# A small VectorE block transpose of the first gathered rows, with its own buffer and semaphore, added to the embedding kernel's start-up

A Trainium2 kernel in raw Bass, reviewed for correctness before it was run.

## The reference

~~~python
import numpy as np
import jax
import jax.numpy as jnp
def _softmax(x, axis=-1):
    return jax.nn.softmax(x, axis=axis)
def _gelu(x):
    return jax.nn.gelu(x, approximate=True)
def _silu(x):
    return jax.nn.silu(x)
def _sigmoid(x):
    return jax.nn.sigmoid(x)
def _layernorm(x, axis=-1, eps=1e-05):
    m = jnp.mean(x, axis=axis, keepdims=True)
    v = jnp.var(x, axis=axis, keepdims=True)
    return (x - m) / jnp.sqrt(v + eps)
def _scatter_add(tgt, idx, src, axis=0):
    return tgt.at[idx].add(src)
def _segment_sum(src, seg, n):
    return jax.ops.segment_sum(src, seg, n)
kernel_name = 'mk_dlrm_tower_d1_rec_r8_2b71e3'
def setup_inputs(seed: int=0):
    np.random.seed(seed)
    _w = jnp.asarray
    def _rec_inputs():
        import jax
        import jax.numpy as jnp
        _tk = jax.random.key(seed)
        ids = jnp.stack([jax.random.randint(jax.random.fold_in(_tk, 200 + f), (2048,), 0, v, jnp.int32) for f, v in enumerate([1000, 1000, 125000, 1250, 1000, 12500, 12500, 12500, 1000, 1000, 1000, 12500, 1000, 1250, 12500, 12500, 1000, 1250, 12500, 1000, 12500, 1000, 12500, 1250, 1000, 1000])], axis=1)
        tbl_0 = 0.05 * jax.random.normal(jax.random.fold_in(_tk, 500 + 0), (1000, 128), jnp.float32)
        tbl_1 = 0.05 * jax.random.normal(jax.random.fold_in(_tk, 500 + 1), (1000, 128), jnp.float32)
        tbl_2 = 0.05 * jax.random.normal(jax.random.fold_in(_tk, 500 + 2), (125000, 128), jnp.float32)
        tbl_3 = 0.05 * jax.random.normal(jax.random.fold_in(_tk, 500 + 3), (1250, 128), jnp.float32)
        tbl_4 = 0.05 * jax.random.normal(jax.random.fold_in(_tk, 500 + 4), (1000, 128), jnp.float32)
        tbl_5 = 0.05 * jax.random.normal(jax.random.fold_in(_tk, 500 + 5), (12500, 128), jnp.float32)
        tbl_6 = 0.05 * jax.random.normal(jax.random.fold_in(_tk, 500 + 6), (12500, 128), jnp.float32)
        tbl_7 = 0.05 * jax.random.normal(jax.random.fold_in(_tk, 500 + 7), (12500, 128), jnp.float32)
        tbl_8 = 0.05 * jax.random.normal(jax.random.fold_in(_tk, 500 + 8), (1000, 128), jnp.float32)
        tbl_9 = 0.05 * jax.random.normal(jax.random.fold_in(_tk, 500 + 9), (1000, 128), jnp.float32)
        tbl_10 = 0.05 * jax.random.normal(jax.random.fold_in(_tk, 500 + 10), (1000, 128), jnp.float32)
        tbl_11 = 0.05 * jax.random.normal(jax.random.fold_in(_tk, 500 + 11), (12500, 128), jnp.float32)
        tbl_12 = 0.05 * jax.random.normal(jax.random.fold_in(_tk, 500 + 12), (1000, 128), jnp.float32)
        tbl_13 = 0.05 * jax.random.normal(jax.random.fold_in(_tk, 500 + 13), (1250, 128), jnp.float32)
        tbl_14 = 0.05 * jax.random.normal(jax.random.fold_in(_tk, 500 + 14), (12500, 128), jnp.float32)
        tbl_15 = 0.05 * jax.random.normal(jax.random.fold_in(_tk, 500 + 15), (12500, 128), jnp.float32)
        tbl_16 = 0.05 * jax.random.normal(jax.random.fold_in(_tk, 500 + 16), (1000, 128), jnp.float32)
        tbl_17 = 0.05 * jax.random.normal(jax.random.fold_in(_tk, 500 + 17), (1250, 128), jnp.float32)
        tbl_18 = 0.05 * jax.random.normal(jax.random.fold_in(_tk, 500 + 18), (12500, 128), jnp.float32)
        tbl_19 = 0.05 * jax.random.normal(jax.random.fold_in(_tk, 500 + 19), (1000, 128), jnp.float32)
        tbl_20 = 0.05 * jax.random.normal(jax.random.fold_in(_tk, 500 + 20), (12500, 128), jnp.float32)
        tbl_21 = 0.05 * jax.random.normal(jax.random.fold_in(_tk, 500 + 21), (1000, 128), jnp.float32)
        tbl_22 = 0.05 * jax.random.normal(jax.random.fold_in(_tk, 500 + 22), (12500, 128), jnp.float32)
        tbl_23 = 0.05 * jax.random.normal(jax.random.fold_in(_tk, 500 + 23), (1250, 128), jnp.float32)
        tbl_24 = 0.05 * jax.random.normal(jax.random.fold_in(_tk, 500 + 24), (1000, 128), jnp.float32)
        tbl_25 = 0.05 * jax.random.normal(jax.random.fold_in(_tk, 500 + 25), (1000, 128), jnp.float32)
        _rk = jax.random.fold_in(_tk, 7)
        r_dense_features = -0.000520686 + 1.00062 * jax.random.normal(jax.random.fold_in(_rk, 101), (2048, 128), jnp.float32)
        W_top1 = 0.0405887 * jax.random.normal(jax.random.fold_in(_tk, 801), (607, 512), jnp.float32)
        W_top2 = 0.0441942 * jax.random.normal(jax.random.fold_in(_tk, 802), (512, 256), jnp.float32)
        W_top3 = 0.0625 * jax.random.normal(jax.random.fold_in(_tk, 803), (256, 1), jnp.float32)
        b_top1 = jnp.zeros((512,), jnp.float32)
        b_top2 = jnp.zeros((256,), jnp.float32)
        return (r_dense_features, ids, tbl_0, tbl_1, tbl_2, tbl_3, tbl_4, tbl_5, tbl_6, tbl_7, tbl_8, tbl_9, tbl_10, tbl_11, tbl_12, tbl_13, tbl_14, tbl_15, tbl_16, tbl_17, tbl_18, tbl_19, tbl_20, tbl_21, tbl_22, tbl_23, tbl_24, tbl_25, W_top1, b_top1, W_top2, b_top2, W_top3)
    r_dense_features, ids, tbl_0, tbl_1, tbl_2, tbl_3, tbl_4, tbl_5, tbl_6, tbl_7, tbl_8, tbl_9, tbl_10, tbl_11, tbl_12, tbl_13, tbl_14, tbl_15, tbl_16, tbl_17, tbl_18, tbl_19, tbl_20, tbl_21, tbl_22, tbl_23, tbl_24, tbl_25, W_top1, b_top1, W_top2, b_top2, W_top3 = _rec_inputs()
    def _L0_rec_setup():
        import jax, jax.numpy as jnp
        import numpy as np
        B, F, D = (2048, 26, 128)
        key = jax.random.key(seed)
        k1, k2 = jax.random.split(key)
        dense_features = jax.random.normal(k1, (B, D), dtype=jnp.float32)
        sparse_values = jax.random.normal(k2, (B, F, D), dtype=jnp.float32)
        return {'dense_features': dense_features, 'sparse_values': sparse_values}
    _L0_rec_all = _L0_rec_setup()
    _L0_rec_in = {k: v for k, v in _L0_rec_all.items() if k in ()}
    del _L0_rec_all
    return {'r_dense_features': r_dense_features, 'ids': ids, 'tbl_0': tbl_0, 'tbl_1': tbl_1, 'tbl_2': tbl_2, 'tbl_3': tbl_3, 'tbl_4': tbl_4, 'tbl_5': tbl_5, 'tbl_6': tbl_6, 'tbl_7': tbl_7, 'tbl_8': tbl_8, 'tbl_9': tbl_9, 'tbl_10': tbl_10, 'tbl_11': tbl_11, 'tbl_12': tbl_12, 'tbl_13': tbl_13, 'tbl_14': tbl_14, 'tbl_15': tbl_15, 'tbl_16': tbl_16, 'tbl_17': tbl_17, 'tbl_18': tbl_18, 'tbl_19': tbl_19, 'tbl_20': tbl_20, 'tbl_21': tbl_21, 'tbl_22': tbl_22, 'tbl_23': tbl_23, 'tbl_24': tbl_24, 'tbl_25': tbl_25, 'W_top1': W_top1, 'b_top1': b_top1, 'W_top2': W_top2, 'b_top2': b_top2, 'W_top3': W_top3}
def reference(r_dense_features, ids, tbl_0, tbl_1, tbl_2, tbl_3, tbl_4, tbl_5, tbl_6, tbl_7, tbl_8, tbl_9, tbl_10, tbl_11, tbl_12, tbl_13, tbl_14, tbl_15, tbl_16, tbl_17, tbl_18, tbl_19, tbl_20, tbl_21, tbl_22, tbl_23, tbl_24, tbl_25, W_top1, b_top1, W_top2, b_top2, W_top3):
    import jax
    import jax.numpy as jnp
    def _L0_rec_ref(dense_features, sparse_values):
        import jax, jax.numpy as jnp
        import numpy as np
        B, F, D = (2048, 26, 128)
        sd = jnp.einsum('bfd,bd->bf', sparse_values, dense_features)
        ss = jnp.einsum('bfd,bgd->bfg', sparse_values, sparse_values)
        iu, ju = jnp.triu_indices(F, k=1)
        pairs = ss[:, iu, ju]
        return jnp.concatenate([dense_features, sd, pairs], axis=1)
    e = jnp.stack([tbl_0[ids[:, 0]], tbl_1[ids[:, 1]], tbl_2[ids[:, 2]], tbl_3[ids[:, 3]], tbl_4[ids[:, 4]], tbl_5[ids[:, 5]], tbl_6[ids[:, 6]], tbl_7[ids[:, 7]], tbl_8[ids[:, 8]], tbl_9[ids[:, 9]], tbl_10[ids[:, 10]], tbl_11[ids[:, 11]], tbl_12[ids[:, 12]], tbl_13[ids[:, 13]], tbl_14[ids[:, 14]], tbl_15[ids[:, 15]], tbl_16[ids[:, 16]], tbl_17[ids[:, 17]], tbl_18[ids[:, 18]], tbl_19[ids[:, 19]], tbl_20[ids[:, 20]], tbl_21[ids[:, 21]], tbl_22[ids[:, 22]], tbl_23[ids[:, 23]], tbl_24[ids[:, 24]], tbl_25[ids[:, 25]]], axis=1)
    z = _L0_rec_ref(r_dense_features, e)
    z = z.reshape(z.shape[0], -1)
    h = jnp.concatenate([z, r_dense_features], axis=1)
    h = jnp.maximum(h @ W_top1 + b_top1, 0.0)
    h = jnp.maximum(h @ W_top2 + b_top2, 0.0)
    y = h @ W_top3
    return y
_drawn_inputs = setup_inputs
def setup_inputs(seed=0):
    import zlib
    import numpy as np
    out = dict(_drawn_inputs(seed))
    spreads = {'b_top1': (0.0, 0.1), 'b_top2': (0.0, 0.1)}
    factors = {}
    for name, (base, spread) in spreads.items():
        noise = np.random.default_rng([zlib.crc32(name.encode()), seed]).standard_normal(out[name].shape)
        drawn = base * np.exp(spread * noise) if base else spread * noise
        out[name] = jnp.asarray(drawn.astype(out[name].dtype))
    for name, factor in factors.items():
        out[name] = (out[name] * factor).astype(out[name].dtype)
    return out
~~~

## The kernel before

This version passed the check below.

~~~python
import concourse.bass as bass
from concourse import mybir
from concourse.alu_op_type import AluOpType as ALU
from contextlib import ExitStack
import itertools
B, F, D = 2048, 26, 128
ROWS = [1000, 1000, 125000, 1250, 1000, 12500, 12500, 12500, 1000, 1000, 1000, 12500, 1000,
        1250, 12500, 12500, 1000, 1250, 12500, 1000, 12500, 1000, 12500, 1250, 1000, 1000]
N1, N2 = 512, 256
P = 128
NF = F + 1
SMALL = min(ROWS)
LOOKUPS = (12, 11, 11, 11)
NO = min(LOOKUPS)
ONEHOT = [f for f in range(F) if ROWS[f] == SMALL][:max(LOOKUPS)]
GATHERED = [f for f in range(F) if f not in ONEHOT]
CH = 256
TILES = CH // P
NCH = B // CH
BOTH = 2 * CH
NPAIR = NCH // 2
Q = 4
NI = NF
QS = CH // Q
PACK = 2
TILE = P // (Q // PACK)
ALONE = len(GATHERED) // 2
UNITS = 2 * ALONE + 1
UNIT = [GATHERED[2 * u:2 * u + 2] for u in range(ALONE)]
ODD = ONEHOT[NO]
RING = 6
RPP = 8
TP = SMALL // RPP
PARTS = 4
PROWS = RPP // PARTS
PLACES = 3
IDSLOTS = 6
RAWS = 8
GPU = 8
GUNITS = QS // GPU
NJ = NF - 1
PAIRS = NF * (NF - 1) // 2
DIST = NF // 2
ZC = -(-PAIRS // P)
ZR = PAIRS // ZC
ZI = ZR // DIST
LAYER2 = 4
FIRST = ("i0 s0 i1 s1 l0 c0 i2 s2 l1 c1 i3 s3 r0 l2 c2 i4 s4 r1 l3 c3 i5 s5 r2 l4 c4 s6 i6 r3 l5 c5 s7 i7 r4 "
         "l6 c6 s8 i8 r5 l7 c7 s9 i9 r6 f l8 c8 s10 i10 l9 c9 s11 i11 r8 l10 c10 r9 j0 l11 c11 e0 e1 e2 e3 r10 j1 "
         "e4 e5 g j2 e6 e7 r11 j3 j4 j5")
SECOND = ("l0 q12 l1 q13 q14 d0 d1 d2 d3 d4 d5 d6 c0 d7 c1 o0 r0 o1 o2 r1 o3 r2 o4 "
          "l2 c2 r3 i6 l3 c3 r4 i7 l4 c4 r5 i8 l5 c5 i9 l6 c6 r6 i10 l7 c7 r7 f l8 c8 r8 l9 c9 r9 l10 c10 r10 "
          "j0 m0 g m1 e0 e1 r11 e2 e3 e4 e5 e6 e7 r12 m2 j1 m3 r13 j2 j3 m4 r14 j4 j5")
LEAD = "l0 l1 r0 o0 o1 r1 d0 d1 d2 d3 d4 d5 d6 c0 d7 c1 r2 o2 r3 o3 o4 r4 "
THIRD = (LEAD + "l2 c2 l3 c3 r5 i6 l4 c4 r6 i7 l5 c5 i8 r7 f l6 c6 i9 l7 c7 r8 i10 l8 c8 r9 l9 c9 l10 c10 r10 "
         "j0 m0 g m1 r11 e0 e1 e2 e3 r12 e4 e5 e6 e7 r13 m2 j1 m3 r14 j2 j3 m4 j4 j5")
LAST = (LEAD + "l2 c2 l3 c3 r5 i6 l4 c4 r6 i7 l5 c5 i8 r7 f l6 c6 i9 l7 c7 r8 i10 l8 c8 r9 l9 c9 r10 g l10 c10 r11 "
        "m0 m1 r12 e0 e1 e2 e3 r13 e4 e5 e6 e7 r14")
TAIL = "k2 d0 d1 d2 d3 d4 d5 d6 d7 k3 k4 o0 o1 o2 o3 o4 m0 m1 m2 m3 m4"
ORDER = [FIRST, SECOND, THIRD, LAST, TAIL]
WEIGHT_DMAS = ZC + 6
DMA = 16
def steps(order):
    return [(step[0], int(step[1:] or 0)) for step in order.split()]
def looked(j):
    return sum(LOOKUPS[:j])
def unit_no(j, u):
    return UNITS * j - (j > 0) + u - (j == 0 and u > ALONE)
def pair(row):
    i, d = divmod(row, DIST)
    if i == NF - 1:
        return NJ - DIST + d, NF - 1
    i, j = divmod(i * (NJ + 1) + d + 1, NJ)
    return min(i, j), max(i, j)
assert sorted(pair(row) for row in range(PAIRS)) == [(a, b) for a in range(NF) for b in range(a + 1, NF)]
Z_DMAS = ZC + 2
def dlrm_tower(nc, dense_t, dense_f, idx, ids_t, tables, w1, b1, w2, b2, w3, y):
    fp32, fp32r, i32, i16 = mybir.dt.float32, mybir.dt.float32r, mybir.dt.int32, mybir.dt.int16
    ACT = mybir.ActivationFunctionType
    dots_dram = nc.dram_tensor("dots_scratch", (2, NI * (NJ + 1), CH), fp32, kind="Internal").ap()
    ctx = ExitStack()
    with ctx:
        def sb(name, shape, dt):
            return ctx.enter_context(nc.sbuf_tensor(name, shape, dt))
        def ps(name, shape, dt):
            return ctx.enter_context(nc.psum_tensor(name, shape, dt))
        def sem(name):
            return ctx.enter_context(nc.semaphore(name))
        feat = sb("feat", [P, 2, CH, NF], fp32)
        table_hi = sb("table_hi", [P, NO + 1, RPP * D], fp32r)
        table_lo = sb("table_lo", [P, NO + 1, RPP * D], fp32r)
        onehot = sb("onehot", [P, PLACES, PROWS, BOTH], fp32r)
        ids_bc = sb("ids_bc", [P, IDSLOTS, BOTH], i16)
        rows = sb("rows", [P, RING, 2, TILES, D], fp32)
        dense_sb = sb("dense_sb", [P, CH], fp32)
        idx_sb = sb("idx_sb", [P, 2, UNITS * 2 * TILES], i32)
        dots = sb("dots", [P, PACK * NJ * QS], fp32)
        zt = sb("zt", [P, ZC + 1, CH], fp32)
        w1_sb = sb("w1_sb", [P, ZC + 1, N1], fp32)
        w2_sb = sb("w2_sb", [P, N1 // P, N2], fp32)
        w3_sb = sb("w3_sb", [P, N2], fp32)
        b1_sb = sb("b1_sb", [P, N1 // P], fp32)
        b2_sb = sb("b2_sb", [P, N2], fp32)
        h1 = sb("h1", [P, N1 // P, CH], fp32)
        h2 = sb("h2", [P, TILES, N2], fp32)
        y_sb = sb("y_sb", [P, B // P], fp32)
        row_i = sb("row_i", [P, 1], i32)
        row_f = sb("row_f", [P, 1], fp32)
        ident = sb("ident", [P, P], fp32)
        diag = h1[:, 2, 0:P].bitcast(i32)
        w1_dense2 = h1[:, 0:2, :].rearrange("p a b -> p (a b)")
        def raw_table(u):
            slot = u % RAWS
            if slot < 3:
                return dots[:, slot * RPP * D:(slot + 1) * RPP * D]
            if slot == 3:
                return zt[:].rearrange("p c b -> p (c b)")
            if slot == 4:
                return h1[:].rearrange("p c b -> p (c b)")
            if slot == 7:
                return w2_sb[:].rearrange("p c n -> p (c n)")
            return w1_sb[:, 2 * (slot - 5):2 * (slot - 4), :].rearrange("p c n -> p (c n)")
        tr_ps = ps("tr_ps", [P, 2, 2, CH], fp32)
        oh_ps = ps("oh_ps", [P, 2, BOTH], fp32)
        dot_ps = ps("dot_ps", [P, 2, 512], fp32)
        mlp_ps = ps("mlp_ps", [P, 2, 512], fp32)
        idx_loaded = [sem(f"idx_loaded{p}") for p in range(2)]
        ids_loaded = [sem(f"ids_loaded{s}") for s in range(IDSLOTS)]
        rows_loaded = [sem(f"rows_loaded{s}") for s in range(RING)]
        dense_loaded = sem("dense_loaded")
        table_loaded = [sem(f"table_loaded{u}") for u in range(NO + 1)]
        dense_out = sem("dense_out")
        weights_loaded = sem("weights_loaded")
        iotas_made = sem("iotas_made")
        ids_shifted = sem("ids_shifted")
        row_f_made = sem("row_f_made")
        ident_made = sem("ident_made")
        hi_made = sem("hi_made")
        lo_made = sem("lo_made")
        w1_summed = sem("w1_summed")
        onehot_made = sem("onehot_made")
        onehot_read = sem("onehot_read")
        transposed = sem("transposed")
        transposed_out = sem("transposed_out")
        looked_up_out = sem("looked_up_out")
        dots_done = sem("dots_done")
        dots_out_act = sem("dots_out_act")
        dots_out_dve = sem("dots_out_dve")
        dots_stored = sem("dots_stored")
        z_loaded = [sem(f"z_loaded{p}") for p in range(2)]
        l1_done = sem("l1_done")
        h1_made = sem("h1_made")
        l2_done = sem("l2_done")
        h2_made = sem("h2_made")
        y_made = sem("y_made")
        y_stored = sem("y_stored")
        def onehot_part(m, part):
            return onehot[0:TP, (PARTS * m + part) % PLACES]
        def feat_view(par, fs):
            v = feat[:, par].rearrange("p b f -> p f b")
            return v[:, fs[0] + 1:fs[-1] + 2:max(fs[-1] - fs[0], 1)]
        def unit_view(u):
            if u == ALONE:
                return feat[:, :, :, ODD + 1]
            return feat_view(int(u > ALONE), UNIT[u % (ALONE + 1)])
        def spare(a, b):
            return feat[:, 0].rearrange("p b f -> p (b f)")[:, a:b]
        def z_of(n):
            if n >= NCH - 2:
                z = n - (NCH - 2)
                return spare(z * (ZC + 1) * CH, (z + 1) * (ZC + 1) * CH).rearrange("p (c b) -> p c b", b=CH)
            return zt[:]
        def dots_of(n):
            if n == NCH - 1:
                return spare(2 * (ZC + 1) * CH, 2 * (ZC + 1) * CH + PACK * NJ * QS)
            return dots[:]
        def dot_rows(t):
            return slice(TILE * t, TILE * t + PACK * NI)
        def dot_copy(n, v, t):
            dst = dots_of(n)[dot_rows(t)].rearrange("p (x g) -> p x g", g=QS)[:, :, v * GPU:(v + 1) * GPU]
            src = dot_ps[dot_rows(t), v % 2, 0:GPU * PACK * NJ].rearrange("p (g x) -> p x g", g=GPU)
            return dst, src
        block = ctx.enter_context(nc.Block())
        @block.sync
        def _(sp):
            def load_idx(j):
                if j >= 2:
                    sp.wait_ge(transposed, unit_no(j - 1, 0))
                sp.dma_start(idx_sb[:, j % 2, :], idx[j]).then_inc(idx_loaded[j % 2], DMA)
            def load_ids(m):
                if m >= IDSLOTS:
                    sp.wait_ge(onehot_made, PARTS * (m - IDSLOTS + 1))
                sp.dma_start(ids_bc[:, m % IDSLOTS, :], ids_t[m:m + 1, :].broadcast_to([P, BOTH])
                             ).then_inc(ids_loaded[m % IDSLOTS], DMA)
            def load_dense(n):
                if n:
                    sp.wait_ge(dense_out, n)
                sp.dma_start(dense_sb[:], dense_f[n]).then_inc(dense_loaded, DMA)
            def load_table(u):
                raw = raw_table(u)
                src = tables[ONEHOT[u]].rearrange("(r c) d -> r (c d)", c=RPP)
                if u >= RAWS:
                    sp.wait_ge(lo_made, u - RAWS + 1)
                if u == 4:
                    sp.wait_ge(ident_made, 1)
                sp.dma_start(raw[0:120], src[0:120]).then_inc(table_loaded[u], DMA)
                sp.dma_start(raw[120:TP], src[120:TP]).then_inc(table_loaded[u], DMA)
            def store_products(n):
                sp.wait_ge(dots_out_act, GUNITS * (n + 1))
                sp.wait_ge(dots_out_dve, GUNITS * (n + 1))
                products = dots_dram[n % 2, 0:NI * NJ, :].rearrange("(i j) b -> i j b", j=NJ)
                for q in range(Q):
                    row = TILE * (q // PACK) + NI * (q % PACK)
                    own = dots_of(n)[row:row + NI].rearrange("p (k j g) -> p k j g", k=PACK, j=NJ)
                    sp.dma_start(products[:, :, q * QS:(q + 1) * QS], own[:, q % PACK]).then_inc(dots_stored, DMA)
            def make_z(n):
                z = z_of(n)
                loaded = z_loaded[n % 2]
                if 0 < n < NCH - 2:
                    sp.wait_ge(l1_done, N1 // P * n)
                sp.dma_start(z[:, ZC, :], dense_t[n]).then_inc(loaded, DMA)
                sp.wait_ge(dots_stored, Q * DMA * (n + 1))
                for c in range(ZC):
                    i0, m = c * ZI, min(ZI, NF - 1 - c * ZI)
                    runs = dots_dram[n % 2, i0 * (NJ + 1) + 1:(i0 + m) * (NJ + 1) + 1, :]
                    sp.dma_start(z[0:m * DIST, c, :],
                                 runs.rearrange("(i d) b -> i d b", d=NJ + 1)[:, 0:DIST, :]
                                 ).then_inc(loaded, DMA)
                sp.dma_start(z[ZR - DIST:ZR, ZC - 1, :], dots_dram[n % 2, NI * NJ - DIST:NI * NJ, :]
                             ).then_inc(loaded, DMA)
            load_idx(0)
            for u in range(IDSLOTS):
                load_ids(u)
                load_table(u)
            for u in range(IDSLOTS, RAWS):
                load_table(u)
            load_dense(0)
            load_idx(1)
            for u in range(RAWS, NO + 1):
                load_table(u)
                load_ids(u - RAWS + IDSLOTS)
            for u in range(NO + 1 - RAWS + IDSLOTS, NO + 1):
                load_ids(u)
            load_dense(1)
            for u in range(3):
                load_ids(looked(1) + u)
            sp.wait_ge(lo_made, RAWS)
            for c in range(ZC):
                sp.dma_start(w1_sb[0:ZR, c, :], w1[D + c * ZR:D + (c + 1) * ZR, :]).then_inc(weights_loaded, DMA)
            sp.dma_start(w1_sb[:, ZC, :], w1[0:D, :]).then_inc(weights_loaded, DMA)
            sp.dma_start(w1_dense2, w1[D + PAIRS:, :]).then_inc(weights_loaded, DMA)
            sp.dma_start(w2_sb[:], w2.rearrange("(c p) n -> p c n", p=P)).then_inc(weights_loaded, DMA)
            sp.dma_start(w3_sb[:], w3.broadcast_to([P, N2])).then_inc(weights_loaded, DMA)
            sp.dma_start(b1_sb[:], b1).then_inc(weights_loaded, DMA)
            sp.dma_start(b2_sb[:], b2.broadcast_to([P, N2])).then_inc(weights_loaded, DMA)
            for j in range(NPAIR):
                n = 2 * j
                if j:
                    store_products(n - 1)
                    for u in range(IDSLOTS, NO - 2):
                        load_ids(looked(j) + u)
                    make_z(n - 1)
                    for u in range(NO - 2, NO):
                        load_ids(looked(j) + u)
                    load_dense(n + 1)
                if j < NPAIR - 1:
                    for u in range(0 if j else 3, IDSLOTS):
                        load_ids(looked(j + 1) + u)
                store_products(n)
                make_z(n)
                if j < NPAIR - 1:
                    load_dense(n + 2)
                if j < NPAIR - 2:
                    load_idx(j + 2)
            store_products(NCH - 1)
            make_z(NCH - 1)
            sp.wait_ge(y_made, TILES * NCH)
            sp.dma_start(y, y_sb[:]).then_inc(y_stored, DMA)
            sp.wait_ge(y_stored, DMA)
        @block.gpsimd
        def _(pool):
            nc.gpsimd.iota(row_i[:], [[1, 1]], base=0, channel_multiplier=-RPP)
            nc.gpsimd.iota(diag, [[1, P]], base=0, channel_multiplier=-1).then_inc(iotas_made, 1)
            for j, u in itertools.product(range(NPAIR), range(UNITS)):
                if j == 0 and u == ALONE:
                    continue
                i = unit_no(j, u)
                if u == 0:
                    pool.wait_ge(idx_loaded[j % 2], DMA * (j // 2 + 1))
                if i >= RING:
                    pool.wait_ge(transposed, i - RING + 1)
                for k in range(2):
                    f = ODD if u == ALONE else UNIT[u % (ALONE + 1)][k]
                    for t in range(TILES):
                        x = (2 * u + k) * TILES + t
                        nc.gpsimd.indirect_dma_start(
                            rows[:, i % RING, k, t, :], None, tables[f],
                            bass.IndirectOffsetOnAxis(ap=idx_sb[:, j % 2, x:x + 1], axis=0),
                        ).then_inc(rows_loaded[i % RING], DMA)
        @block.scalar
        def _(act):
            def split_hi(u):
                act.wait_ge(table_loaded[u], 2 * DMA)
                nc.scalar.activation(table_hi[0:TP, u, :], raw_table(u)[0:TP], ACT.Copy).then_inc(hi_made, 1)
            def shift_ids(m):
                act.wait_ge(ids_loaded[m % IDSLOTS], DMA * (m // IDSLOTS + 1))
                ids = ids_bc[:, m % IDSLOTS, :]
                nc.scalar.activation(ids, ids, ACT.Identity, bias=row_f[:, 0:1]).then_inc(ids_shifted, 1)
            def dense_to_feat(n):
                act.wait_ge(dense_loaded, DMA * (n + 1))
                nc.scalar.activation(feat_view(n % 2, [-1])[:, 0], dense_sb[:], ACT.Copy).then_inc(dense_out, 1)
            def transposed_to_feat(j, u):
                i = unit_no(j, u)
                act.wait_ge(transposed, i + 1)
                nc.scalar.activation(unit_view(u), tr_ps[:, i % 2], ACT.Copy).then_inc(transposed_out, 1)
            def looked_up_to_feat(j, u):
                m = looked(j) + u
                act.wait_ge(onehot_read, PARTS * (m + 1))
                if j:
                    act.wait_ge(dots_done, 2 * j * GUNITS)
                both = feat[:, :, :, ONEHOT[u] + 1]
                nc.scalar.activation(both, oh_ps[:, m % 2, :].rearrange("p (c b) -> p c b", c=2), ACT.Copy
                                     ).then_inc(looked_up_out, 1)
            def dots_to_sbuf(n, v):
                act.wait_ge(dots_done, n * GUNITS + v + 1)
                if v == 0 and 0 < n < NCH - 1:
                    act.wait_ge(dots_stored, Q * DMA * n)
                nc.scalar.activation(*dot_copy(n, v, 0), ACT.Copy).then_inc(dots_out_act, 1)
            def relu1(n, x):
                if n == 0 and x == 0:
                    act.wait_ge(weights_loaded, WEIGHT_DMAS * DMA)
                    act.wait_ge(w1_summed, 1)
                act.wait_ge(l1_done, n * (N1 // P) + x + 1)
                nc.scalar.activation(h1[:, x, :], mlp_ps[:, x % 2, 0:CH], ACT.Relu,
                                     bias=b1_sb[:, x:x + 1]).then_inc(h1_made, 1)
            act.wait_ge(iotas_made, 1)
            nc.scalar.activation(row_f[:], row_i[:], ACT.Copy).then_inc(row_f_made, 1)
            act.wait_ge(row_f_made, 1)
            for j in range(NPAIR + 1):
                n = 2 * j
                for kind, x in steps(ORDER[j]):
                    if kind == "i":
                        shift_ids(looked(j) + x)
                    if kind == "j":
                        shift_ids(looked(j + 1) + x)
                    if kind == "s":
                        split_hi(x)
                    if kind == "c":
                        looked_up_to_feat(j, x)
                    if kind == "r":
                        transposed_to_feat(j, x)
                    if kind == "q":
                        transposed_to_feat(j - 1, x)
                    if kind == "f":
                        dense_to_feat(n)
                    if kind == "g":
                        dense_to_feat(n + 1)
                    if kind == "d":
                        dots_to_sbuf(n - 1, x)
                    if kind == "e":
                        dots_to_sbuf(n, x)
                    if kind in "kom" and x < LAYER2:
                        relu1(n - 3 + "kom".index(kind), x)
        @block.vector
        def _(dve):
            dve.wait_ge(iotas_made, 1)
            nc.vector.tensor_scalar(ident[:], diag, 0.0, None, ALU.is_equal).then_inc(ident_made, 1)
            def split_lo(u):
                dve.wait_ge(hi_made, u + 1)
                nc.vector.tensor_tensor(table_lo[0:TP, u, :], raw_table(u)[0:TP],
                                        table_hi[0:TP, u, :].bitcast(fp32), ALU.subtract).then_inc(lo_made, 1)
            def make_part(m, part):
                if part == 0:
                    dve.wait_ge(ids_shifted, m + 1)
                if PARTS * m + part >= PLACES:
                    dve.wait_ge(onehot_read, PARTS * m + part + 1 - PLACES)
                for c in range(PROWS):
                    last = nc.vector.tensor_scalar(onehot_part(m, part)[:, c, :], ids_bc[0:TP, m % IDSLOTS, :],
                                                   float(part * PROWS + c), None, ALU.is_equal)
                last.then_inc(onehot_made, 1)
            def dots_to_sbuf(n):
                for v in range(GUNITS):
                    dve.wait_ge(dots_done, n * GUNITS + v + 1)
                    if v == 0 and 0 < n < NCH - 1:
                        dve.wait_ge(dots_stored, Q * DMA * n)
                    nc.vector.tensor_copy(*dot_copy(n, v, 1)).then_inc(dots_out_dve, 1)
            def layer3(n):
                if n:
                    dve.wait_ge(y_made, n * TILES)
                for t in range(TILES):
                    dve.wait_ge(l2_done, n * TILES + t + 1)
                    nc.vector.tensor_tensor(h2[:, t, :], mlp_ps[:, t, 0:N2], b2_sb[:], ALU.add).then_inc(h2_made, 1)
                for t in range(TILES):
                    dve.wait_ge(h2_made, n * TILES + t + 1)
                    nc.vector.scalar_tensor_tensor(h2[:, t, :], h2[:, t, :], 0.0, w3_sb[:], ALU.max, ALU.mult,
                                                   accum_out=y_sb[:, n * TILES + t:n * TILES + t + 1]
                                                   ).then_inc(y_made, 1)
            for u in range(NO + 1):
                split_lo(u)
                for part in range(PARTS):
                    make_part(u, part)
            dve.wait_ge(weights_loaded, WEIGHT_DMAS * DMA)
            nc.vector.tensor_tensor(w1_sb[:, ZC, :], w1_sb[:, ZC, :], w1_dense2, ALU.add).then_inc(w1_summed, 1)
            for j in range(NPAIR):
                n = 2 * j
                if j:
                    for i in range(PLACES, 2 * PARTS + PLACES):
                        make_part(looked(j) + i // PARTS, i % PARTS)
                    dots_to_sbuf(n - 1)
                    layer3(n - 2)
                    for i in range(2 * PARTS + PLACES, NO * PARTS):
                        make_part(looked(j) + i // PARTS, i % PARTS)
                if j < NPAIR - 1:
                    for i in range(PLACES):
                        make_part(looked(j + 1) + i // PARTS, i % PARTS)
                dots_to_sbuf(n)
                if 0 < j < NPAIR - 1:
                    layer3(n - 1)
            dots_to_sbuf(NCH - 1)
            for n in range(NCH - 3, NCH):
                layer3(n)
        @block.tensor
        def _(pe):
            def transposes(j, u):
                i = unit_no(j, u)
                pe.wait_ge(rows_loaded[i % RING], DMA * TILES * 2 * (i // RING + 1))
                if i == 0:
                    pe.wait_ge(ident_made, 1)
                if i >= 2:
                    pe.wait_ge(transposed_out, i - 1)
                for k in range(2):
                    for t in range(TILES):
                        last = nc.tensor.transpose(tr_ps[:, i % 2, k, t * P:(t + 1) * P], rows[:, i % RING, k, t, :],
                                                   ident[:])
                last.then_inc(transposed, 1)
            def lookup(j, u):
                m = looked(j) + u
                if j == 0:
                    pe.wait_ge(hi_made, u + 1)
                    pe.wait_ge(lo_made, u + 1)
                if m >= 2:
                    pe.wait_ge(looked_up_out, m - 1)
                for part in range(PARTS):
                    pe.wait_ge(onehot_made, PARTS * m + part + 1)
                    for table in (table_hi, table_lo):
                        for c in range(PROWS):
                            row = part * PROWS + c
                            last = nc.tensor.matmul(oh_ps[:, m % 2, :], table[0:TP, u, row * D:(row + 1) * D],
                                                    onehot_part(m, part)[:, c, :],
                                                    start=(table is table_hi and row == 0),
                                                    stop=(table is table_lo and row == RPP - 1))
                    last.then_inc(onehot_read, 1)
            def dot_products(n, v):
                if v == 0:
                    pe.wait_ge(transposed_out, unit_no(n // 2, UNITS if n % 2 else ALONE + (n > 0)))
                    pe.wait_ge(looked_up_out, looked(n // 2 + 1))
                    pe.wait_ge(dense_out, n + 1)
                if n or v >= 2:
                    pe.wait_ge(dots_out_act, n * GUNITS + v - 1)
                    pe.wait_ge(dots_out_dve, n * GUNITS + v - 1)
                for gi in range(GPU):
                    for t in range(Q // PACK):
                        b0 = Q * (v * GPU + gi) + PACK * t
                        batches = feat[:, n % 2, b0:b0 + PACK, :]
                        last = nc.tensor.matmul(dot_ps[dot_rows(t), v % 2, gi * PACK * NJ:(gi + 1) * PACK * NJ],
                                                batches.rearrange("p q f -> p (q f)"),
                                                batches[:, :, 0:NJ],
                                                start=True, stop=True)
                last.then_inc(dots_done, 1)
            def layer1(n, x):
                if x == 0:
                    pe.wait_ge(z_loaded[n % 2], DMA * Z_DMAS * (n // 2 + 1))
                    if n == 0:
                        pe.wait_ge(weights_loaded, WEIGHT_DMAS * DMA)
                        pe.wait_ge(w1_summed, 1)
                if x < 2 and n:
                    pe.wait_ge(h2_made, n * TILES - 1 + x)
                if x >= 2:
                    pe.wait_ge(h1_made, n * (N1 // P) + x - 1)
                for c in range(ZC + 1):
                    m = ZR if c < ZC else P
                    last = nc.tensor.matmul(mlp_ps[:, x % 2, 0:CH], w1_sb[0:m, c, x * P:(x + 1) * P],
                                            z_of(n)[0:m, c, :], start=(c == 0), stop=(c == ZC))
                last.then_inc(l1_done, 1)
            def layer2(n):
                for t in range(TILES):
                    for c in range(N1 // P):
                        if t == 0 and c in (0, N1 // P - 1):
                            pe.wait_ge(h1_made, (N1 // P) * (n + 1) - (c == 0))
                        last = nc.tensor.matmul(mlp_ps[:, t, 0:N2], h1[:, c, t * P:(t + 1) * P],
                                                w2_sb[:, c, :], start=(c == 0), stop=(c == N1 // P - 1))
                    last.then_inc(l2_done, 1)
            for j in range(NPAIR + 1):
                n = 2 * j
                for kind, x in steps(ORDER[j]):
                    if kind == "l":
                        lookup(j, x)
                    if kind == "r":
                        transposes(j, x)
                    if kind == "q":
                        transposes(j - 1, x)
                    if kind == "d":
                        dot_products(n - 1, x)
                    if kind == "e":
                        dot_products(n, x)
                    if kind in "kom" and x < LAYER2:
                        layer1(n - 3 + "kom".index(kind), x)
                    if kind in "kom" and x == LAYER2:
                        layer2(n - 3 + "kom".index(kind))
def kernel(**inputs):
    import numpy as np
    import concourse.bacc as bacc
    from concourse.bass_utils import run_bass_kernel_spmd
    nc = bacc.Bacc("TRN2", target_bir_lowering=False, num_devices=1, dynamic_dma_scratch_size=4096)
    ids = np.ascontiguousarray(inputs["ids"])
    dense = np.asarray(inputs["r_dense_features"])
    ids16 = ids.view(np.int16).reshape(B, F, -1)[:, :, 0]
    def grouped(a):
        return a.reshape(Q, QS, -1).transpose(1, 0, 2).reshape(CH, -1)
    def rows_of(n, fs):
        return grouped(ids[n * CH:(n + 1) * CH, fs]).reshape(TILES, P, -1).transpose(1, 2, 0).reshape(P, -1)
    idx = np.stack([np.concatenate([rows_of(n, GATHERED), rows_of(n, [ODD]), rows_of(n + 1, [ODD]),
                                    rows_of(n + 1, GATHERED)], 1) for n in range(0, NCH, 2)])
    looked_up = np.concatenate([np.concatenate([grouped(ids16[n * CH:(n + 1) * CH, ONEHOT[:LOOKUPS[n // 2]]]).T
                                                for n in (2 * j, 2 * j + 1)], 1) for j in range(NPAIR)])
    place = {ab: row for row, ab in enumerate((a, b) for a in range(NF) for b in range(a + 1, NF))}
    order = np.r_[0:D, [D + place[pair(row)] for row in range(PAIRS)], D + PAIRS:2 * D + PAIRS]
    arrays = {
        "dense_t": dense.reshape(NCH, CH, D).transpose(0, 2, 1),
        "dense_f": np.stack([grouped(dense[n * CH:(n + 1) * CH]).T for n in range(NCH)]),
        "idx": idx,
        "ids_t": looked_up,
    }
    for f in range(F):
        arrays[f"tbl_{f}"] = inputs[f"tbl_{f}"]
    arrays["W_top1"], arrays["W_top2"] = np.asarray(inputs["W_top1"])[order], inputs["W_top2"]
    arrays["b_top1"] = np.asarray(inputs["b_top1"]).reshape(-1, P).T
    for name in ("b_top2", "W_top3"):
        arrays[name] = np.asarray(inputs[name]).reshape(1, N2)
    arrays = {name: np.ascontiguousarray(a) for name, a in arrays.items()}
    aps = {name: nc.dram_tensor(name + "_dram", a.shape, mybir.dt.from_np(a.dtype), kind="ExternalInput").ap()
           for name, a in arrays.items()}
    y = nc.dram_tensor("y_dram", (P, B // P), mybir.dt.float32, kind="ExternalOutput").ap()
    dlrm_tower(nc, aps["dense_t"], aps["dense_f"], aps["idx"], aps["ids_t"], [aps[f"tbl_{f}"] for f in range(F)],
               aps["W_top1"], aps["b_top1"], aps["W_top2"], aps["b_top2"], aps["W_top3"], y)
    r = run_bass_kernel_spmd(nc, [{name + "_dram": a for name, a in arrays.items()}], core_ids=[0])
    return r.results[0]["y_dram"].T.reshape(B, 1)
~~~

## The change

The change adds a VectorE transpose that runs once, early in the kernel, on part of the first gathered embedding unit. VectorE waits until all four gathers into ring slot 0 have landed. It then transposes two 32×32 fp32 blocks from partitions 64–95 of `rows` into a small buffer `tst` on partitions 32–63 and raises `weights_x`. The lookup, dot-product and MLP pipeline is left as it was, so the step exercises the VectorE transpose path beside the existing TensorE one.

~~~diff
--- before.py
+++ after.py
@@ -104,8 +104,9 @@
         h1 = sb("h1", [P, N1 // P, CH], fp32)
         h2 = sb("h2", [P, TILES, N2], fp32)
         y_sb = sb("y_sb", [P, B // P], fp32)
         row_i = sb("row_i", [P, 1], i32)
+        tst = sb('tst', [P, 64], fp32)
         row_f = sb("row_f", [P, 1], fp32)
         ident = sb("ident", [P, P], fp32)
         diag = h1[:, 2, 0:P].bitcast(i32)
         w1_dense2 = h1[:, 0:2, :].rearrange("p a b -> p (a b)")
@@ -128,8 +129,9 @@
         ids_loaded = [sem(f"ids_loaded{s}") for s in range(IDSLOTS)]
         rows_loaded = [sem(f"rows_loaded{s}") for s in range(RING)]
         dense_loaded = sem("dense_loaded")
         table_loaded = [sem(f"table_loaded{u}") for u in range(NO + 1)]
+        weights_x = sem("weights_x")
         dense_out = sem("dense_out")
         weights_loaded = sem("weights_loaded")
         iotas_made = sem("iotas_made")
         ids_shifted = sem("ids_shifted")
@@ -364,8 +366,10 @@
         @block.vector
         def _(dve):
             dve.wait_ge(iotas_made, 1)
             nc.vector.tensor_scalar(ident[:], diag, 0.0, None, ALU.is_equal).then_inc(ident_made, 1)
+            dve.wait_ge(rows_loaded[0], 64)
+            nc.vector.transpose(tst[32:64].rearrange('p (x b) -> p x b', x=2), rows[64:96, 0, :, 0, 32:64]).then_inc(weights_x, 1)
             def split_lo(u):
                 dve.wait_ge(hi_made, u + 1)
                 nc.vector.tensor_tensor(table_lo[0:TP, u, :], raw_table(u)[0:TP],
                                         table_hi[0:TP, u, :].bitcast(fp32), ALU.subtract).then_inc(lo_made, 1)
~~~

## The check

The check is the build for the chip, then a run in the instruction-level simulator with its race detector on. The run must end, and the outputs must be finite and agree with the reference within bounds. The ways it can end:

A. it passes
B. a data race: two accesses to the same memory (SBUF, PSUM or DRAM) that nothing orders, a PSUM bank conflict among them
C. a semaphore race: a wait that different increments can meet, or an increment or clear that is not ordered with a wait and can change what the wait sees
D. deadlock or hang: instructions wait on each other for ever, whether the build finds the cycle, the simulator stops, or the run times out
E. NaN or inf turns up in an output or on the way
F. wrong values: finite, but they differ from the reference by more than the check allows
G. a read of memory that was never written or still holds another tile's data, or an access out of bounds
H. the build refuses the kernel: no space, an operand or instruction that the hardware rules do not allow, or a check of the builder such as low-precision accumulation
I. the chip stops the program with an error

## The review, before the run

**Ring slot 0 reused while VectorE reads it (highest risk).** The new instruction reads `rows[64:96, 0, :, 0, 32:64]`. The gather for unit 6 rewrites that slot after only `pool.wait_ge(transposed, i - RING + 1)`, which is `transposed >= 1`. `transposed` comes from TensorE, and `ident_made` is raised before the new read, so at first sight nothing holds the gather back.

The TensorE order closes this. In `FIRST`, TensorE runs `l0`, `l1`, then `r0`. `lookup(0, 0)` does `pe.wait_ge(lo_made, u + 1)`, and `lo_made` reaches 1 only in `split_lo(0)`, which follows the transpose in VectorE's queue.

The chain is: transpose, `split_lo(0)`, `l0`, `r0`, `transposed`, gather 6. It relies on VectorE completing in order. The passing version relies on the same thing: in `make_part` only the last of two compares carries `onehot_made`, yet SP reloads `ids_bc` on that count.

**Count on `rows_loaded[0]`.** Unit 0 issues 2 × `TILES` = 4 gathers at 16 each, which is 64. The new wait therefore needs all four, and both `k` blocks at `t = 0` have been written. The next increments on this semaphore come from unit 6, which is ordered after the wait by the same chain. TensorE's own wait on unit 0 is also 64. No ambiguous wait remains.

**Deadlock.** VectorE now stalls on a gather before `split_lo(0)`.
- The gather needs the two iotas and `idx_loaded[0]`.
- `load_idx(0)` is SP's first DMA and waits on nothing.
- Units 0 to 5 skip the `transposed` wait.
- SP's `load_table(4)` needs `ident_made`, which is raised before the new wait.

Nothing upstream of the 64 depends on later VectorE work.

**`tst` and `weights_x`.** `tst` is a separate allocation with one writer and no reader. `weights_x` is raised once and never waited on. About 54 semaphores are in use, against the 256 on the core, of which some are reserved.

**SBUF space.** Bytes per partition:
- `feat` 55296, and the two tables 98304 together
- `onehot` 12288, `ids_bc` 6144, `rows` 12288
- `dots` 13312, `zt` 4096, `w1_sb` 8192, `w2_sb` 4096, `h1` 4096, `h2` 2048
- the small ones: `dense_sb`, `w3_sb` and `b2_sb` at 1024 each, `ident` 512, `idx_sb` 480, `y_sb` 64, and a few scalars

The total is about 224.3 thousand bytes. The Trainium skill's SBUF page gives 224 KiB active, or 229376 bytes. Subtracting the 4096-byte scratch requested leaves 225280. Roughly 900 bytes were free and `tst` takes 256, so it fits with about 640 left. That is tight if there are reservations the code does not show.

**Shapes and operand rules.** Both sides are [32, 2, 32] fp32 in SBUF: `tst[32:64]` viewed with x=2, and a slice with `k` stride 256 and unit inner step. Each inner run is exactly 32, and the partition ranges start on quadrant boundaries (64 and 32). The skill's VectorE page says this transpose works in 32×32 blocks from SBUF to SBUF, which fits.

There is one SBUF input, so the hang rule about two inputs in different quadrants cannot apply. What the code does not settle is whether the builder and simulator take a three-dimensional pattern, 4-byte elements, and different input and output start partitions. This call deserves the least trust.

**Uninitialised data.** Slot 0 is fully gathered on all 128 partitions before the read. The table rows are finite, and a transpose does no arithmetic.

**Numerics.** No existing operand is written or redirected. `ident`, `diag` and the table splits are unchanged. The output depends on nothing in `tst`. VectorE merely starts its split and one-hot work later.

**PSUM.** The change does not touch PSUM.

Chances: A 75%, B 5%, C 1%, D 2%, E 1%, F 1%, G 2%, H 12%, I 1%.

Forecast: A

## The result

The version passed the check.

## An earlier try

An earlier version of this change failed with a data race:

~~~text
RaceCondition: Single-core race (core 0)
WRITE(feat) without proper synchronization with prior op WRITE(feat) which is DVE instruction #2, but this WRITE is only synchronized with DVE instructions through #0.
Prior Instruction I-1650 : DVE StreamTranspose wait:S[rows_loaded0]>=64 out=[dt.float32@feat_set+444098:[[13824, 32], [1, 2], [3456, 2], [27, 32]]] in=[dt.float32@rows_set+196640:[[3072, 32], [128, 4], [1, 32]]]  update:S[h2_made]++1
Current Instruction I-1651 : DVE StreamTranspose out=[dt.float32@feat_set+444098:[[13824, 32], [27, 32]]] in=[dt.float32@rows_set+196640:[[3072, 32], [1, 32]]]  update:S[h2_made]++1
~~~

From that version to this one:

~~~diff
--- before.py
+++ after.py
@@ -105,6 +105,7 @@
         h2 = sb("h2", [P, TILES, N2], fp32)
         y_sb = sb("y_sb", [P, B // P], fp32)
         row_i = sb("row_i", [P, 1], i32)
+        tst = sb('tst', [P, 64], fp32)
         row_f = sb("row_f", [P, 1], fp32)
         ident = sb("ident", [P, P], fp32)
         diag = h1[:, 2, 0:P].bitcast(i32)
@@ -129,6 +130,7 @@
         rows_loaded = [sem(f"rows_loaded{s}") for s in range(RING)]
         dense_loaded = sem("dense_loaded")
         table_loaded = [sem(f"table_loaded{u}") for u in range(NO + 1)]
+        weights_x = sem("weights_x")
         dense_out = sem("dense_out")
         weights_loaded = sem("weights_loaded")
         iotas_made = sem("iotas_made")
@@ -366,8 +368,7 @@
             dve.wait_ge(iotas_made, 1)
             nc.vector.tensor_scalar(ident[:], diag, 0.0, None, ALU.is_equal).then_inc(ident_made, 1)
             dve.wait_ge(rows_loaded[0], 64)
-            nc.vector.transpose(feat[32:64].rearrange("p a b f -> p f a b")[:, 2:4, 0, 0:256].rearrange("p f (a b) -> p f a b", a=2)[:, :, :, 64:96], rows[64:96, 0, :, :, 32:64]).then_inc(h2_made, 1)
-            nc.vector.transpose(feat[32:64].rearrange("p a b f -> p f a b")[:, 2, 0, 64:96], rows[64:96, 0, 0, 0, 32:64]).then_inc(h2_made, 1)
+            nc.vector.transpose(tst[32:64].rearrange('p (x b) -> p x b', x=2), rows[64:96, 0, :, 0, 32:64]).then_inc(weights_x, 1)
             def split_lo(u):
                 dve.wait_ge(hi_made, u + 1)
                 nc.vector.tensor_tensor(table_lo[0:TP, u, :], raw_table(u)[0:TP],
~~~

## Which parts matter

Each of these was run through the same check:

- the change without its part at lines 368 to 368 (from `def split_lo(u):`) of the kernel before: passed the check

## Why

**One writer.** The earlier try decides this place. It issued two VectorE transposes in a row into `feat`, with no wait between them. The message gives both outputs the same start, `feat_set+444098`. The second pattern, `[[13824, 32], [27, 32]]`, is the first block of the first pattern, so all of the second write lies inside the first.

The detector said the second write was "only synchronized with DVE instructions through #0", while the prior write was instruction #2. Issue order on one engine therefore did not count as order between two overlapping writes.

This version has one transpose, into `tst`, which no other instruction writes or reads. A second unwaited transpose over the same part of `tst` would be the same kind of pair (not run).

**Ring slot 0.** The read of `rows[64:96, 0, :, 0, 32:64]` must end before the gathers of unit 6 refill slot 0. The pool engine waits there for `transposed >= 1`.
- TensorE runs `l0`, `l1`, `r0` in the `FIRST` list, and `r0` makes that first increment.
- `lookup(0, 0)` holds `pe.wait_ge(lo_made, u + 1)`, and that increment comes from `split_lo(0)`, which stands after the transpose.

The link needs an increment by a later VectorE instruction to cover earlier ones. The passing kernel before already relies on that: in `make_part` only `last` raises `onehot_made`, yet TensorE reads the product of both compares. This does not conflict with the earlier try, where no wait on any increment stood between the two writes.

Moved below the whole `split_lo`/`make_part` loop, the read would lose this chain. `l0`, `l1` and `r0` could finish first, and unit 6 could overwrite the slot (not run).

**The count of 64.** Unit 0 issues four gathers of 16 each. The read takes `t = 0` for both `k`, which are the first and third gathers, so only the full total proves that both landed. The Trainium skill's page "DMA: Bandwidth & Descriptors" says a partial count does not show which bytes have arrived. A wait for 32 or 48 would have left the read exposed (not run). Unit 6 cannot add to this count early, by the same chain.

**The semaphore.** `weights_x` has one increment and no wait. The earlier try raised `h2_made` twice instead. That would have met `dve.wait_ge(h2_made, n * TILES + t + 1)` for both tiles of chunk 0 before `layer3` wrote `h2`, and TensorE's first waits on `h2_made` before `mlp_ps` was read. No run reported this: the shown message names only the `feat` race.

**Progress.** VectorE's new wait stands after `ident_made`, which SP needs before `load_table(4)`. The gathers need only the pool engine's iotas and `load_idx(0)`, SP's first DMA. Units 0 to 5 have no ring wait. Nothing they need comes from VectorE.

**Build and space.** The earlier message already shows `StreamTranspose` with fp32, several dimensions, input at partition 64 and output at partition 32 reaching the simulator. This version passed with a smaller pattern. `tst` adds 256 bytes per partition and fits.

**The run without the transpose part.** It also passed. The pass needs nothing from the transpose, and the two declarations alone are harmless.

**Not settled.** Nothing reads `tst`, so no run shows that the transposed values are the ones wanted. No run isolates the single ordering links; they are read from the code.

## On a chip

The check compares only `y`, so a chip run would still have to show what this fp32 transpose, with input at partition 64 and output at partition 32, writes into `tst`; the skill's VectorE page gives 32×32 blocks, SBUF to SBUF, and times only bf16. The hang rule on that page needs two SBUF tensor inputs in different quadrants, and this instruction has one.

## The review in hindsight

The forecast was right. Two steps decided it: the chain "transpose, `split_lo(0)`, `l0`, `r0`, `transposed`, gather 6", and the line "`tst` is a separate allocation with one writer and no reader". The second keeps this version clear of the pair of overlapping writes that the earlier try's message names.

The counts on `rows_loaded[0]`, the deadlock walk and the space total all hold. The doubt about pattern, element size and start partitions was a fair one from the code alone; the build accepted them.

One phrase is easily read too broadly. "It relies on VectorE completing in order" is justified there only as far as a later increment covering earlier instructions, which is what `make_part` shows. The earlier try shows that the check's detector does not take two adjacent VectorE instructions writing the same bytes as ordered by the queue. The review's argument never needed that stronger claim, but a reader could take it from the wording.

## What to carry to other kernels

When an instruction is added to VectorE's queue, treat two cases apart: overlapping accesses by two VectorE instructions, at least one of them a write, need a wait or an explicit drain between them, while a consumer that waits on a later increment of the same engine may be covered. For a read of a ring slot, follow the refill's wait back through every engine to an increment that stands after the read. Give an added instruction its own semaphore, since one more increment on a counted semaphore can let later waits on it pass early. A pass does not show that a result on which no output depends has the right values.
